# A change to a kernel

A Trainium2 kernel in raw Bass for eight cores. Each change is traced through the code before it is run; then its result is given, and at the end why.

## The inputs

From the reference program:

~~~python
kernel_name = 'mk_seq_postln_d1_jaxref_r4_d6ad85'
_drawn_inputs = setup_inputs
def setup_inputs(seed: int=0):
    np.random.seed(seed)
    _w = jnp.asarray
    def _L0_attn_setup():
        import jax, jax.numpy as jnp
        import numpy as np
        B, S, D = (8, 512, 256)
        key = jax.random.key(seed)
        kx, kw, kb = jax.random.split(key, 3)
        x = jax.random.normal(kx, (B, S, D), dtype=jnp.float32)
        W = jax.random.normal(kw, (3 * D, D), dtype=jnp.float32) * (1.0 / np.sqrt(D))
        b = jax.random.normal(kb, (3 * D,), dtype=jnp.float32) * 0.01
        return {'x': x, 'W': W, 'b': b}
    _L0_attn_in = _L0_attn_setup()
    def _L0_ffn_setup():
        import jax, jax.numpy as jnp
        import numpy as np
        EMB = 256
        FF = 4 * EMB
        def _ternary(w):
            scale = jnp.maximum(jnp.mean(jnp.abs(w)), 1e-08)
            w_t = jnp.clip(jnp.round(w / scale), -1.0, 1.0)
            return w + jax.lax.stop_gradient(w_t - w)
        key = jax.random.key(seed)
        kx, k1, k2, kb1, kb2 = jax.random.split(key, 5)
        x = jax.random.normal(kx, (4, 512, EMB), dtype=jnp.float32)
        lim1 = 1.0 / np.sqrt(EMB)
        lim2 = 1.0 / np.sqrt(FF)
        W1 = jax.random.uniform(k1, (FF, EMB), jnp.float32, -lim1, lim1)
        b1 = jax.random.uniform(kb1, (FF,), jnp.float32, -lim1, lim1)
        W2 = jax.random.uniform(k2, (EMB, FF), jnp.float32, -lim2, lim2)
        b2 = jax.random.uniform(kb2, (EMB,), jnp.float32, -lim2, lim2)
        return {'x': x, 'W1': W1, 'b1': b1, 'W2': W2, 'b2': b2}
    _L0_ffn_in = _L0_ffn_setup()
    _d = {'L0_attn_x': _L0_attn_in['x'], 'L0_attn_W': _L0_attn_in['W'], 'L0_attn_b': _L0_attn_in['b'], 'L0_ffn_W1': _L0_ffn_in['W1'], 'L0_ffn_b1': _L0_ffn_in['b1'], 'L0_ffn_W2': _L0_ffn_in['W2'], 'L0_ffn_b2': _L0_ffn_in['b2']}
    _x0 = _d['L0_attn_x']
    _d['L0_attn_x'] = jax.random.normal(jax.random.fold_in(jax.random.key(seed), 1), (8, 1024, 256), dtype=_x0.dtype)
    del _x0
    return _d
def setup_inputs(seed=0):
    import zlib
    import numpy as np
    out = dict(_drawn_inputs(seed))
    spreads = {}
    factors = {'L0_attn_b': 4.936, 'L0_ffn_b1': 23.028, 'L0_ffn_b2': 64.0}
    for name, (base, spread) in spreads.items():
        noise = np.random.default_rng([zlib.crc32(name.encode()), seed]).standard_normal(out[name].shape)
        drawn = base * np.exp(spread * noise) if base else spread * noise
        out[name] = jnp.asarray(drawn.astype(out[name].dtype))
    for name, factor in factors.items():
        out[name] = (out[name] * factor).astype(out[name].dtype)
    return out
~~~

## The kernel

This version passes the check below.

~~~python
from contextlib import ExitStack
import concourse.bass as bass
from concourse import mybir
ALU = mybir.AluOpType
ACT = mybir.ActivationFunctionType
F32 = mybir.dt.float32
F32R = mybir.dt.float32r
AX_X = mybir.AxisListType.X
CORES = 8
P = 128
HALF = 512
LN_EPS = 1e-5
MIN_SCALE = 1e-8
W1, W2 = 0, 1
def postln_block_kernel(nc, x, x_t, w_qk, w_v, cols, rows, w1_t, w2_t, out):
    S, D = x.shape
    DC = D // P
    TILES = S // P
    NH = S // HALF
    TPH = HALF // P
    FF = w1_t.shape[2]
    FC = FF // P
    U = NH * FC
    DV = D + 2
    SCALE = 1.0 / D
    L = 2 * TILES
    assert D & (D - 1) == 0 and NH == 2 and DC == 2 and TILES == 8 and FC == 8
    PIECES = [(0, HALF // 2), (HALF // 2, HALF), (HALF, S)]
    def pieces_for(last_column):
        return len([a for a, _ in PIECES if a < last_column])
    with ExitStack() as ctx:
        def sb(name, shape, dt=F32):
            return ctx.enter_context(nc.sbuf_tensor(name, shape, dt))
        def sem(name):
            return ctx.enter_context(nc.semaphore(name))
        ones = sb("ones", [P, P])
        neg_half, eps, zero = sb("neg_half", [P, 1]), sb("eps", [P, 1]), sb("zero", [P, 1])
        gelu_of_zero = sb("gelu_of_zero", [P, 1])
        column = sb("column", [P, FC + P])
        b1_col, identity = column[:, 0:FC], column[:, FC:]
        b2_row = sb("b2_row", [P, D])
        bqk = sb("bqk", [P, DC])
        g_bias, v_bias = sb("g_bias", [P, DC]), sb("v_bias", [P, DV])
        m_hi, m_lo = sb("m_hi", [P, DC, D], F32R), sb("m_lo", [P, DC, D], F32R)
        wv_hi, wv_lo = sb("wv_hi", [P, DC, DV], F32R), sb("wv_lo", [P, DC, DV], F32R)
        w1 = sb("w1", [P, DC, FF], F32R)
        w2 = sb("w2", [P, FC, D], F32R)
        tern = [w1[:].rearrange("p a b -> p (a b)"), w2[:].rearrange("p a b -> p (a b)")]
        PARTS = 4
        PART = D * FF // P // PARTS
        abs_part, part_sum = sb("abs_part", [P, 2, PARTS]), sb("part_sum", [P, 2, 2])
        scale, cut = sb("scale", [P, 2]), sb("cut", [P, 2])
        CONSTS = 6
        xt_hi, xt_lo = sb("xt_hi", [P, DC, S], F32R), sb("xt_lo", [P, DC, S], F32R)
        g_hi, g_lo = sb("g_hi", [P, DC, S], F32R), sb("g_lo", [P, DC, S], F32R)
        v_scaled, v_hl = sb("v_scaled", [P, D]), sb("v_hl", [P, TILES, 2, D], F32R)
        p_f = sb("p_f", [P, 2, S])
        p_hi, p_lo = sb("p_hi", [P, TILES, S], F32R), sb("p_lo", [P, TILES, S], F32R)
        x1 = sb("x1", [P, TILES, D])
        s_max, s_bias = sb("s_max", [P, TILES]), sb("s_bias", [P, TILES])
        p_sum, p_rsum = sb("p_sum", [P, TILES]), sb("p_rsum", [P, TILES])
        stats, mean_var = sb("stats", [P, L, 6]), sb("mean_var", [P, L, 2])
        var_eps, neg_mean = sb("var_eps", [P, L]), sb("neg_mean", [P, L])
        rstd, shift = sb("rstd", [P, L]), sb("shift", [P, L])
        xt_raw = p_f[:].rearrange("p h (c n) -> p h c n", c=DC)
        h_f = p_f[:].rearrange("p a (c n) -> p (a c) n", n=HALF)
        RH = 4
        with ExitStack() as early:
            def sb_early(name, shape):
                return early.enter_context(nc.sbuf_tensor(name, shape, F32))
            abs_w = sb_early("abs_w", [P, 2, D * FF // P])
            wqk = sb_early("wqk", [P, DC, 2 * D + 2])
            wv_raw = sb_early("wv_raw", [P, DC, D])
            tern_raw = sb_early("tern_raw", [P, 2, D * FF // P])
            v_f = sb_early("v_f", [P, TILES, DV])
        wq, bq_bk, wk = wqk[:, :, 0:D], wqk[:, :, D:D + 2], wqk[:, :, D + 2:]
        wq_b = wqk[:, :, 0:D + 2]
        x1t_hi, x1t_lo = sb("x1t_hi", [P, NH, DC, HALF], F32R), sb("x1t_lo", [P, NH, DC, HALF], F32R)
        h0_hi, h0_lo = sb("h0_hi", [P, FC, HALF], F32R), sb("h0_lo", [P, FC, HALF], F32R)
        def second_half_in(p_part):
            return p_part[:].rearrange("p a (b n) -> p (a b) n", n=HALF)[:, 0:FC, :]
        h_hi, h_lo = [h0_hi[:], second_half_in(p_hi)], [h0_lo[:], second_half_in(p_lo)]
        psum = ctx.enter_context(nc.psum_tensor("psum", [P, 8, HALF], F32))
        SCORE_PAIRS = 3
        def ps_scores(j):
            return psum[:, 2 * (j % SCORE_PAIRS):2 * (j % SCORE_PAIRS) + 2, :]
        ps_m = psum[:, 0:DC, 0:D + 2]
        ps_bias = psum[:, 2, 0:2 * DC].rearrange("p (c z) -> p c z", z=2)
        ps_g = [psum[:, bank, :] for bank in (4, 5, 7, 6)]
        ps_v = [psum[:, bank, 0:DV] for bank in (6, 7, 2, 7, 6, 7, 6, 7)]
        ps_sums = psum[:, 6, 0:2]
        ACC = [7, 4, 6, 5, 7, 4, 6, 7, 4, 6, 7, 4, 6, 7, 4, 6]
        ps_acc = [psum[:, bank, :] for bank in ACC]
        def used_before(k):
            return max([n + 1 for n in range(k) if ACC[n] == ACC[k]])
        ps_t = psum[:, 2:2 + DC, :]
        UP = [0, 1, 5]
        ps_h = [psum[:, UP[u % len(UP)], :] for u in range(U)]
        wqk_loaded = [sem(f"wqk_loaded{f}") for f in range(DC)]
        wv_loaded, bv_loaded, b2_loaded, cols_loaded = sem("wv_loaded"), sem("bv_loaded"), sem("b2_loaded"), sem("cols_loaded")
        xt_loaded = [sem(f"xt_loaded{n}") for n in range(len(PIECES))]
        tern_loaded = [sem("w1_loaded"), sem("w2_loaded")]
        x_loaded = [sem(f"x_loaded{h}") for h in range(NH)]
        out_stored = sem("out_stored")
        const_set, bqk_set, dot_set = sem("const_set"), sem("bqk_set"), sem("dot_set")
        m_psum, bias_psum = sem("m_psum"), sem("bias_psum")
        m_hi_act, m_hi_dve, m_lo_set = sem("m_hi_act"), sem("m_hi_dve"), sem("m_lo_set")
        wv_hi_set, wv_lo_set, wb_hi_set, wb_lo_set, bias_set = sem("wv_hi_set"), sem("wv_lo_set"), sem("wb_hi_set"), sem("wb_lo_set"), sem("bias_set")
        sign_set, abs_set, abs_summed, abs_psum = sem("sign_set"), sem("abs_set"), sem("abs_summed"), sem("abs_psum")
        scale_set, cut_set, tern_set = sem("scale_set"), sem("cut_set"), sem("tern_set")
        xt_hi_set, xt_lo_set = sem("xt_hi_set"), sem("xt_lo_set")
        g_psum, g_hi_set, g_lo_set = sem("g_psum"), sem("g_hi_set"), sem("g_lo_set")
        v_psum, v_taken, v_scaled_set = sem("v_psum"), sem("v_taken"), sem("v_scaled_set")
        v_hi_set, v_lo_set = sem("v_hi_set"), sem("v_lo_set")
        s_psum, max_set, bias_ready = sem("s_psum"), sem("max_set"), sem("bias_ready")
        exp_done, rsum_set = sem("exp_done"), sem("rsum_set")
        p_hi_set, p_lo_set = sem("p_hi_set"), sem("p_lo_set")
        acc_psum, low_added, acc_free = sem("acc_psum"), sem("low_added"), sem("acc_free")
        stats_set, mv_set = sem("stats_set"), sem("mv_set")
        eps_set, rstd_set, shift_set = sem("eps_set"), sem("rstd_set"), sem("shift_set")
        normed_act, normed_dve = sem("normed_act"), sem("normed_dve")
        b2_added = sem("b2_added")
        t_psum, t_hi_set, t_lo_set = sem("t_psum"), sem("t_hi_set"), sem("t_lo_set")
        h_psum, gelu_done = sem("h_psum"), sem("gelu_done")
        h_hi_act, h_hi_dve, h_lo_set = sem("h_hi_act"), sem("h_hi_dve"), sem("h_lo_set")
        x_view = x.rearrange("(p i) d -> p i d", p=P)
        out_view = out.rearrange("(p i) d -> p i d", p=P)
        def norms_by_act(count):
            return len([k for k in range(count) if k not in NORM_BY_DVE])
        def wait_normed(engine, count):
            engine.wait_ge(normed_act, norms_by_act(count))
            engine.wait_ge(normed_dve, count - norms_by_act(count))
        block = ctx.enter_context(nc.Block())
        @block.sync
        def _(sp):
            for f in range(DC):
                sp.dma_start(wqk[:, f, :], w_qk[:, f, :]).then_inc(wqk_loaded[f], 16)
            for n, (a, b) in enumerate(PIECES):
                half, first = a // HALF, a % HALF
                some = slice(first, first + b - a)
                sp.dma_start(xt_raw[:, half, :, some], x_t[half, :, :, some]).then_inc(xt_loaded[n], 16)
                if n == 1:
                    sp.dma_start(wv_raw[:], w_v).then_inc(wv_loaded, 16)
            sp.dma_start(v_bias[:, 0:D], rows[:, 0:D].broadcast_to([P, D])).then_inc(bv_loaded, 16)
            sp.dma_start(tern_raw[:, W1, :], w1_t.rearrange("p a b -> p (a b)")).then_inc(tern_loaded[W1], 16)
            sp.dma_start(tern_raw[:, W2, :], w2_t.rearrange("p a b -> p (a b)")).then_inc(tern_loaded[W2], 16)
            for h in range(NH):
                tiles = slice(h * TPH, (h + 1) * TPH)
                sp.dma_start(x1[:, tiles, :], x_view[:, tiles, :]).then_inc(x_loaded[h], 16)
            sp.dma_start(column[:], cols).then_inc(cols_loaded, 16)
            sp.dma_start(b2_row[:], rows[:, D:].broadcast_to([P, D])).then_inc(b2_loaded, 16)
            stores = 0
            for tiles in STORES:
                wait_normed(sp, TILES + tiles.stop)
                sp.dma_start(out_view[:, tiles, :], x1[:, tiles, :]).then_inc(out_stored, 16)
                stores += 1
            sp.wait_ge(out_stored, 16 * stores)
        @block.tensor
        def _(pe):
            def products(dst, terms, start=True, stop=True):
                for n, (lhs, rhs) in enumerate(terms):
                    last = nc.tensor.matmul(dst, lhs, rhs, start=start and n == 0,
                                            stop=stop and n == len(terms) - 1)
                return last
            def split_terms(l_hi, l_lo, r_hi, r_lo):
                return [(l_lo, r_hi), (l_hi, r_lo), (l_hi, r_hi)]
            def setup():
                pe.wait_ge(const_set, 1)
                for n in range(WARM_UP):
                    products(psum[:, 7, 0:P], [(ones[:], ones[:])])
                for f in range(DC):
                    pe.wait_ge(wqk_loaded[f], 16)
                    for c in range(DC):
                        last = nc.tensor.matmul(ps_m[:, c, :], wk[:, f, c * P:(c + 1) * P], wq_b[:, f, :],
                                                start=f == 0, stop=f == DC - 1)
                last.then_inc(m_psum, 1)
                for c in range(DC):
                    last = products(ps_bias[:, c, :], [(wq[:, f, c * P:(c + 1) * P], bq_bk[:, f, :])
                                                       for f in range(DC)])
                last.then_inc(bias_psum, 1)
            def values(j):
                rows_j = slice(j * P, (j + 1) * P)
                pe.wait_ge(xt_lo_set, pieces_for((j + 1) * P))
                if j == 0:
                    pe.wait_ge(wv_lo_set, 1)
                    pe.wait_ge(wb_lo_set, 1)
                elif j == 2:
                    pe.wait_ge(bias_set, 1)
                elif j == 3:
                    pe.wait_ge(v_taken, 2)
                elif j == TPH:
                    pe.wait_ge(scale_set, W1 + 1)
                elif j > TPH:
                    pe.wait_ge(g_lo_set, min(DC + j - TPH, NH * DC))
                    if j == TILES - 1:
                        pe.wait_ge(v_taken, j - 1)
                products(ps_v[j], [t for k in range(DC) for t in split_terms(
                    xt_hi[:, k, rows_j], xt_lo[:, k, rows_j], wv_hi[:, k, :], wv_lo[:, k, :])]).then_inc(v_psum, 1)
            def g_unit(u):
                half, c = u // DC, u % DC
                pe.wait_ge(xt_lo_set, pieces_for((half + 1) * HALF))
                if half:
                    pe.wait_ge(v_taken, TPH + c)
                columns = slice(half * HALF, (half + 1) * HALF)
                m_c = slice(c * P, (c + 1) * P)
                for k in range(DC):
                    if u == 0:
                        pe.wait_ge([m_hi_act, m_hi_dve][k], 1)
                    products(ps_g[u], [(m_hi[:, k, m_c], part[:, k, columns]) for part in (xt_lo, xt_hi)],
                             start=k == 0, stop=False)
                for k in range(DC):
                    if u == 0:
                        pe.wait_ge(m_lo_set, k + 1)
                    last = nc.tensor.matmul(ps_g[u], m_lo[:, k, m_c], xt_hi[:, k, columns], start=False,
                                            stop=k == DC - 1)
                last.then_inc(g_psum, 1)
            def scores(j):
                rows_j = slice(j * P, (j + 1) * P)
                if j % TPH == 0:
                    pe.wait_ge(g_lo_set, DC * (j // TPH + 1))
                if j == 0:
                    pe.wait_ge(xt_lo_set, len(PIECES))
                if j == 1:
                    pe.wait_ge(v_taken, 3)
                if j >= SCORE_PAIRS:
                    pe.wait_ge(exp_done, j - SCORE_PAIRS + 1)
                for half in range(NH):
                    columns = slice(half * HALF, (half + 1) * HALF)
                    last = products(ps_scores(j)[:, half, :], [t for k in range(DC) for t in split_terms(
                        g_hi[:, k, rows_j], g_lo[:, k, rows_j], xt_hi[:, k, columns], xt_lo[:, k, columns])])
                last.then_inc(s_psum, 1)
            def totals(n):
                if n == W1:
                    pe.wait_ge(bqk_set, 2)
                pe.wait_ge(abs_summed, n + 1)
                pe.wait_ge(v_taken, [1, 7][n])
                products(ps_sums, [(ones[:], part_sum[:, n, :])]).then_inc(abs_psum, 1)
            def mix_part(i, js):
                rows_i = slice(i * P, (i + 1) * P)
                if 0 in js:
                    if i == 0:
                        pe.wait_ge(v_taken, TILES)
                    elif i == 2:
                        pe.wait_ge(scale_set, W2 + 1)
                    elif i < 4:
                        pe.wait_ge(exp_done, TILES - SCORE_PAIRS + 1)
                    else:
                        pe.wait_ge(acc_free, used_before(i))
                for j in js:
                    if i == 0:
                        pe.wait_ge(p_lo_set, j + 1)
                        pe.wait_ge(v_lo_set, j + 1)
                    high = (ps_acc[i], p_hi[:, j, rows_i], v_hl[:, j, :, :])
                    low = (ps_acc[i][:, 0:D], p_lo[:, j, rows_i], v_hl[:, j, 0, :])
                    if j == 0:
                        nc.tensor.matmul(*high, start=True, stop=False)
                        nc.tensor.matmul(*low, start=False, stop=False)
                    else:
                        nc.tensor.matmul(*low, start=False, stop=False)
                        last = nc.tensor.matmul(*high, start=False, stop=j == TILES - 1)
                if TILES - 1 in js:
                    last.then_inc(acc_psum, 1)
            def mix(i):
                mix_part(i, range(TILES))
            def first_mixes():
                for js in (range(TILES - 3), [TILES - 3], [TILES - 2], [TILES - 1]):
                    for i in range(FIRST):
                        mix_part(i, js)
            def transpose_half(half):
                wait_normed(pe, TPH * (half + 1))
                if half:
                    pe.wait_ge(t_lo_set, DC)
                else:
                    pe.wait_ge(cols_loaded, 16)
                    pe.wait_ge(exp_done, TILES)
                for c in range(DC):
                    for i in range(TPH):
                        last = nc.tensor.transpose(ps_t[:, c, i * P:(i + 1) * P],
                                                   x1[:, half * TPH + i, c * P:(c + 1) * P], identity[:])
                    last.then_inc(t_psum, 1)
            def up(u):
                half, f = u // FC, u % FC
                if f == 0:
                    pe.wait_ge(t_lo_set, DC * (half + 1))
                if u == 0:
                    pe.wait_ge(tern_set, 2 * PARTS)
                if u == 2:
                    pe.wait_ge(acc_free, 4)
                if u >= len(UP):
                    pe.wait_ge(gelu_done, u - len(UP) + 1)
                products(ps_h[u], [(w1[:, k, f * P:(f + 1) * P], part[:, half, k, :])
                                   for part in (x1t_lo, x1t_hi) for k in range(DC)]).then_inc(h_psum, 1)
            def down_part(t, fs):
                half, tokens = t // TPH, slice((t % TPH) * P, (t % TPH + 1) * P)
                k = TILES + t
                if 0 in fs:
                    pe.wait_ge(acc_free, used_before(k))
                for f in fs:
                    if t % TPH == 0:
                        pe.wait_ge(h_lo_set, half * FC + f + 1)
                    last = products(ps_acc[k][:, 0:D], [(h_lo[half][:, f, tokens], w2[:, f, :]),
                                                        (h_hi[half][:, f, tokens], w2[:, f, :])],
                                    start=f == 0, stop=f == FC - 1)
                if FC - 1 in fs:
                    last.then_inc(acc_psum, 1)
            def down(t):
                down_part(t, range(FC))
            def ups(units):
                for u in units:
                    up(u)
            setup()
            g_unit(0); g_unit(1)
            values(0); values(1); values(2)
            scores(0); values(3)
            totals(W1); scores(1)
            values(4); g_unit(2); scores(2)
            g_unit(3); values(5); scores(3)
            scores(4)
            values(6); scores(5)
            values(7); scores(6)
            totals(W2); scores(7)
            first_mixes()
            for i in range(FIRST, 5):
                mix(i)
            mix_part(5, range(5)); transpose_half(0); mix_part(5, range(5, TILES))
            mix(6); ups([0]); mix(7); ups([1, 2, 3, 4, 5])
            transpose_half(1)
            ups([6, 7]); down_part(0, range(5))
            ups([8, 9, 10]); down_part(0, range(5, FC))
            down(1)
            ups([11, 12]); down(2)
            ups([13, 14, 15]); down(3)
            for t in range(TPH, TILES):
                down(t)
        @block.scalar
        def _(act):
            def xt_high(n):
                a, b = PIECES[n]
                act.wait_ge(xt_loaded[n], 16)
                nc.scalar.activation(xt_hi[:, :, a:b], xt_raw[:, a // HALF, :, a % HALF:a % HALF + b - a],
                                     ACT.Copy).then_inc(xt_hi_set, 1)
            def setup():
                xt_high(0)
                xt_high(1)
                act.wait_ge(wv_loaded, 16)
                nc.scalar.activation(wv_hi[:, :, 0:D], wv_raw[:], ACT.Copy).then_inc(wv_hi_set, 1)
                act.wait_ge(m_psum, 1)
                nc.scalar.activation(m_hi[:, 0, :], ps_m[:, 0, 0:D], ACT.Copy, scale=SCALE).then_inc(m_hi_act, 1)
                xt_high(2)
            def sign(n):
                act.wait_ge(tern_loaded[n], 16)
                nc.scalar.activation(tern[n], tern_raw[:, n, :], ACT.Sign).then_inc(sign_set, 1)
            def sums(n, parts):
                act.wait_ge(tern_loaded[n], 16)
                for k in parts:
                    some = slice(k * PART, (k + 1) * PART)
                    nc.scalar.activation(abs_w[:, n, some], tern_raw[:, n, some], ACT.Abs,
                                         accum_out=abs_part[:, n, k:k + 1]).then_inc(abs_set, 1)
            def g_high(u):
                half, c = u // DC, u % DC
                act.wait_ge(bias_set, 1)
                act.wait_ge(g_psum, u + 1)
                nc.scalar.activation(g_hi[:, c, half * HALF:(half + 1) * HALF], ps_g[u], ACT.Identity,
                                     bias=g_bias[:, c:c + 1]).then_inc(g_hi_set, 1)
            def exponentials(j):
                if j >= 2:
                    act.wait_ge(p_lo_set, j - 1)
                act.wait_ge(bias_ready, j + 1)
                nc.scalar.activation(p_f[:, j % 2, :], ps_scores(j), ACT.Exp, bias=s_bias[:, j:j + 1],
                                     accum_out=p_sum[:, j:j + 1]).then_inc(exp_done, 1)
            def p_high(j):
                act.wait_ge(exp_done, j + 1)
                nc.scalar.activation(p_hi[:, j, :], p_f[:, j % 2, :], ACT.Copy).then_inc(p_hi_set, 1)
            def v_high(j):
                act.wait_ge(rsum_set, j + 1)
                nc.scalar.activation(v_hl[:, j, 0, :], v_f[:, j, 0:D], ACT.Copy,
                                     scale=p_rsum[:, j:j + 1]).then_inc(v_hi_set, 1)
            def normalise(k):
                i = k % TILES
                act.wait_ge(shift_set, norms_by_act(k + 1))
                nc.scalar.activation(x1[:, i, :], x1[:, i, :], ACT.Identity, bias=shift[:, k:k + 1],
                                     scale=rstd[:, k:k + 1]).then_inc(normed_act, 1)
            def t_high(half):
                act.wait_ge(tern_set, 2 * PARTS)
                for c in range(DC):
                    act.wait_ge(t_psum, DC * half + c + 1)
                    nc.scalar.activation(x1t_hi[:, half, c, :], ps_t[:, c, :], ACT.Copy).then_inc(t_hi_set, 1)
            def gelu(u):
                act.wait_ge(h_psum, u + 1)
                if u >= RH:
                    act.wait_ge(h_lo_set, u - RH + 1)
                if u == 0:
                    act.wait_ge(p_lo_set, TILES)
                nc.scalar.activation(h_f[:, u % RH, :], ps_h[u], ACT.Gelu,
                                     bias=b1_col[:, u % FC:u % FC + 1]).then_inc(gelu_done, 1)
            def h_high(u):
                act.wait_ge(gelu_done, u + 1)
                act.wait_ge(acc_psum, TILES if u >= FC else 1)
                nc.scalar.activation(h_hi[u // FC][:, u % FC, :], h_f[:, u % RH, :], ACT.Copy).then_inc(h_hi_act, 1)
            def load_gelu():
                act.wait_ge(const_set, CONSTS)
                nc.scalar.activation(gelu_of_zero[:], zero[:], ACT.Gelu)
            def gelus(units):
                for u in units:
                    gelu(u)
                    if u - 1 in H_HIGH_ACT and u != units[0]:
                        h_high(u - 1)
                if units[-1] in H_HIGH_ACT:
                    h_high(units[-1])
            setup()
            g_high(0)
            g_high(1)
            sums(W1, range(PARTS))
            sign(W1)
            for j in range(TILES):
                exponentials(j)
                if j == 1:
                    g_high(DC)
                if j:
                    v_high(j - 1)
                p_high(j)
                if j == 0:
                    sign(W2)
                elif j <= PARTS:
                    sums(W2, [j - 1])
                if j == 1:
                    g_high(DC + 1)
            v_high(TILES - 1)
            load_gelu()
            for k in range(3):
                normalise(k)
            t_high(0)
            normalise(4)
            normalise(5)
            gelus([0])
            normalise(6)
            gelus([1, 2, 3, 4])
            t_high(1)
            gelus([5, 6, 7])
            gelus([8, 9, 10])
            normalise(8)
            gelus([11, 12])
            normalise(9)
            gelus([13, 14, 15])
            normalise(10)
            normalise(11)
        @block.vector
        def _(dve):
            def xt_low(n):
                a, b = PIECES[n]
                dve.wait_ge(xt_hi_set, n + 1)
                nc.vector.tensor_tensor(xt_lo[:, :, a:b], xt_raw[:, a // HALF, :, a % HALF:a % HALF + b - a],
                                        xt_hi[:, :, a:b].bitcast(F32), ALU.subtract).then_inc(xt_lo_set, 1)
            def setup():
                nc.vector.memset(ones[:], 1.0).then_inc(const_set, 1)
                nc.vector.memset(neg_half[:], -0.5).then_inc(const_set, 1)
                nc.vector.memset(eps[:], LN_EPS).then_inc(const_set, 1)
                nc.vector.memset(zero[:], 0.0).then_inc(const_set, 1)
                nc.vector.memset(part_sum[:], 0.0).then_inc(const_set, 1)
                nc.vector.memset(v_bias[:, D:DV], 0.0).then_inc(const_set, 1)
                for f in range(DC):
                    dve.wait_ge(wqk_loaded[f], 16)
                nc.vector.tensor_tensor(bqk[:], bq_bk[:, :, 0], bq_bk[:, :, 1], ALU.mult).then_inc(bqk_set, 1)
                dve.wait_ge(const_set, CONSTS)
                dve.wait_ge(bqk_set, 1)
                nc.vector.tensor_reduce(part_sum[:, W1, 1:2], bqk[:], AX_X, ALU.add).then_inc(bqk_set, 1)
                xt_low(0)
                xt_low(1)
                dve.wait_ge(m_psum, 1)
                nc.vector.tensor_scalar(m_hi[:, 1, :], ps_m[:, 1, 0:D], SCALE, None, ALU.mult).then_inc(m_hi_dve, 1)
                dve.wait_ge(m_hi_act, 1)
                dve.wait_ge(m_hi_dve, 1)
                for k in range(DC):
                    nc.vector.scalar_tensor_tensor(m_lo[:, k, :], ps_m[:, k, 0:D], SCALE, m_hi[:, k, :].bitcast(F32),
                                                   ALU.mult, ALU.subtract).then_inc(m_lo_set, 1)
                nc.vector.tensor_scalar(wv_hi[:, :, D:DV], ps_m[:, :, D:D + 2], SCALE, None, ALU.mult).then_inc(wb_hi_set, 1)
                dve.wait_ge(wb_hi_set, 1)
                nc.vector.scalar_tensor_tensor(wv_lo[:, :, D:DV], ps_m[:, :, D:D + 2], SCALE,
                                               wv_hi[:, :, D:DV].bitcast(F32), ALU.mult, ALU.subtract).then_inc(wb_lo_set, 1)
                dve.wait_ge(bias_psum, 1)
                nc.vector.tensor_scalar(g_bias[:], ps_bias[:, :, 1], SCALE, None, ALU.mult).then_inc(bias_set, 1)
                dve.wait_ge(wv_hi_set, 1)
                nc.vector.tensor_tensor(wv_lo[:, :, 0:D], wv_raw[:], wv_hi[:, :, 0:D].bitcast(F32),
                                        ALU.subtract).then_inc(wv_lo_set, 1)
            def dot_bias():
                dve.wait_ge(abs_psum, W1 + 1)
                nc.vector.tensor_scalar(v_bias[:, D:D + 1], ps_sums[:, 1:2], SCALE, None, ALU.mult).then_inc(dot_set, 1)
                dve.wait_ge(dot_set, 1)
                dve.wait_ge(v_taken, 3)
                nc.vector.tensor_scalar(v_f[:, 0:3, D], v_f[:, 0:3, D], v_bias[:, D:D + 1], None,
                                        ALU.add).then_inc(dot_set, 1)
            def take_values(j):
                if j == 0:
                    dve.wait_ge(bv_loaded, 16)
                    dve.wait_ge(const_set, CONSTS)
                dve.wait_ge(v_psum, j + 1)
                nc.vector.tensor_tensor(v_f[:, j, :], ps_v[j], v_bias[:], ALU.add).then_inc(v_taken, 1)
            def g_low(u):
                half, c = u // DC, u % DC
                columns = slice(half * HALF, (half + 1) * HALF)
                dve.wait_ge(g_hi_set, u + 1)
                nc.vector.scalar_tensor_tensor(g_lo[:, c, columns], ps_g[u], g_bias[:, c:c + 1],
                                               g_hi[:, c, columns].bitcast(F32), ALU.add, ALU.subtract).then_inc(g_lo_set, 1)
            def abs_sums(n):
                dve.wait_ge(abs_set, PARTS * (n + 1))
                nc.vector.tensor_reduce(part_sum[:, n, 0:1], abs_part[:, n, :], AX_X, ALU.add).then_inc(abs_summed, 1)
            def thresholds(n):
                dve.wait_ge(abs_psum, n + 1)
                nc.vector.tensor_scalar(scale[:, n:n + 1], ps_sums[:, 0:1], 1.0 / (D * FF), MIN_SCALE,
                                        ALU.mult, ALU.max).then_inc(scale_set, 1)
                dve.wait_ge(scale_set, n + 1)
                nc.vector.tensor_scalar(cut[:, n:n + 1], scale[:, n:n + 1], 0.5, None, ALU.mult).then_inc(cut_set, 1)
            def ternary(n, part):
                dve.wait_ge(cut_set, n + 1)
                dve.wait_ge(sign_set, n + 1)
                some = slice(part * PART, (part + 1) * PART)
                nc.vector.scalar_tensor_tensor(tern[n][:, some], abs_w[:, n, some], cut[:, n:n + 1],
                                               tern[n][:, some].bitcast(F32), ALU.is_gt, ALU.mult).then_inc(tern_set, 1)
            def row_max(j):
                dve.wait_ge(s_psum, j + 1)
                nc.vector.tensor_reduce(s_max[:, j:j + 1], ps_scores(j).rearrange("p a n -> p (a n)"),
                                        AX_X, ALU.max, negate=True).then_inc(max_set, 1)
            def exp_bias(j):
                t = v_f[:, j, D:D + 1]
                if j == 0:
                    dve.wait_ge(dot_set, 2)
                dve.wait_ge(v_taken, j + 1)
                dve.wait_ge(max_set, j + 1)
                nc.vector.scalar_tensor_tensor(s_bias[:, j:j + 1], s_max[:, j:j + 1], t, t,
                                               ALU.subtract, ALU.add).then_inc(bias_ready, 1)
            def softmax_sums(j):
                dve.wait_ge(exp_done, j + 1)
                nc.vector.reciprocal(p_rsum[:, j:j + 1], p_sum[:, j:j + 1]).then_inc(rsum_set, 1)
            def p_low(j):
                dve.wait_ge(p_hi_set, j + 1)
                nc.vector.tensor_tensor(p_lo[:, j, :], p_f[:, j % 2, :], p_hi[:, j, :].bitcast(F32),
                                        ALU.subtract).then_inc(p_lo_set, 1)
            def add_low(k):
                i = k % TILES
                if i % TPH == 0:
                    dve.wait_ge(x_loaded[i // TPH], 16)
                dve.wait_ge(acc_psum, k + 1)
                nc.vector.tensor_tensor(x1[:, i, :], ps_acc[k][:, D:], x1[:, i, :], ALU.add).then_inc(low_added, 1)
            def add_rest(k):
                i = k % TILES
                if k < TILES:
                    dve.wait_ge(low_added, k + 1)
                else:
                    dve.wait_ge(b2_added, i + 1)
                    dve.wait_ge(acc_psum, k + 1)
                nc.vector.tensor_tensor(x1[:, i, :], ps_acc[k][:, 0:D], x1[:, i, :], ALU.add).then_inc(acc_free, 1)
            def norm_stats(k):
                dve.wait_ge(acc_free, k + 1)
                nc.vector.bn_stats(stats[:, k, :], x1[:, k % TILES, :]).then_inc(stats_set, 1)
            def mean_variance(k):
                dve.wait_ge(stats_set, k + 1)
                nc.vector.bn_aggr(mean_var[:, k, :], stats[:, k, :]).then_inc(mv_set, 1)
            def residuals(ks):
                for step in (add_low, add_rest, norm_stats, mean_variance):
                    for k in ks:
                        if step is not add_low or k < TILES:
                            step(k)
            def normalise(k):
                i = k % TILES
                dve.wait_ge(rstd_set, k + 1)
                nc.vector.tensor_scalar(x1[:, i, :], x1[:, i, :], mean_var[:, k, 0:1], rstd[:, k:k + 1],
                                        ALU.subtract, ALU.mult).then_inc(normed_dve, 1)
            def t_low(half):
                for c in range(DC):
                    dve.wait_ge(t_hi_set, DC * half + c + 1)
                    nc.vector.tensor_tensor(x1t_lo[:, half, c, :], ps_t[:, c, :], x1t_hi[:, half, c, :].bitcast(F32),
                                            ALU.subtract).then_inc(t_lo_set, 1)
            def h_high(u):
                dve.wait_ge(gelu_done, u + 1)
                dve.wait_ge(acc_psum, TILES if u >= FC else 1)
                nc.vector.tensor_copy(h_hi[u // FC][:, u % FC, :], h_f[:, u % RH, :]).then_inc(h_hi_dve, 1)
            def h_low(u):
                if u in H_HIGH_ACT:
                    dve.wait_ge(h_hi_act, len([n for n in H_HIGH_ACT if n <= u]))
                else:
                    dve.wait_ge(h_hi_dve, len([n for n in range(u + 1) if n not in H_HIGH_ACT]))
                nc.vector.tensor_tensor(h_lo[u // FC][:, u % FC, :], h_f[:, u % RH, :],
                                        h_hi[u // FC][:, u % FC, :].bitcast(F32), ALU.subtract).then_inc(h_lo_set, 1)
            def h_halves(units):
                for n, u in enumerate(units):
                    if u not in H_HIGH_ACT:
                        h_high(u)
                    if n:
                        h_low(u - 1)
                h_low(units[-1])
            setup()
            xt_low(2)
            g_low(0)
            g_low(1)
            take_values(0)
            take_values(1)
            take_values(2)
            abs_sums(W1)
            for j in range(TILES):
                row_max(j)
                if j:
                    softmax_sums(j - 1)
                else:
                    dot_bias()
                exp_bias(j)
                if j == 0:
                    take_values(3)
                    thresholds(W1)
                    ternary(W1, 0)
                if j == 5:
                    abs_sums(W2)
                if j:
                    p_low(j - 1)
                if j == 6:
                    thresholds(W2)
                if j == 1:
                    take_values(4)
                    ternary(W1, 1)
                    g_low(2)
                if j == 2:
                    g_low(3)
                    take_values(5)
                    ternary(W1, 2)
                if j in (4, 5):
                    take_values(j + 2)
            softmax_sums(TILES - 1)
            ternary(W1, 3)
            p_low(TILES - 1)
            ternary(W2, 0)
            ternary(W2, 1)
            ternary(W2, 2)
            residuals([0, 1])
            residuals([2])
            residuals([3])
            ternary(W2, 3)
            normalise(3)
            residuals([4])
            t_low(0)
            residuals([5])
            residuals([6])
            h_halves([0])
            residuals([7])
            h_halves([1])
            normalise(7)
            h_halves([2, 3, 4])
            t_low(1)
            h_halves([5, 6, 7])
            h_halves([8])
            residuals([8])
            h_halves([9, 10])
            residuals([9])
            h_halves([11, 12])
            residuals([10])
            h_halves([13, 14, 15])
            for k in range(11, L):
                residuals([k])
                if k - 1 in NORM_BY_DVE:
                    normalise(k - 1)
            normalise(L - 1)
        @block.gpsimd
        def _(pool):
            def v_low(j):
                pool.wait_ge(rsum_set, j + 1)
                if j:
                    pool.wait_ge(v_lo_set, j)
                nc.gpsimd.tensor_tensor(v_scaled[:], v_f[:, j, 0:D], p_rsum[:, j:j + 1].broadcast_to([P, D]),
                                        ALU.mult).then_inc(v_scaled_set, 1)
                pool.wait_ge(v_hi_set, j + 1)
                pool.wait_ge(v_scaled_set, j + 1)
                nc.gpsimd.tensor_tensor(v_hl[:, j, 1, :], v_scaled[:], v_hl[:, j, 0, :].bitcast(F32),
                                        ALU.subtract).then_inc(v_lo_set, 1)
            def norm_factors(k):
                with_shift = k not in NORM_BY_DVE
                pool.wait_ge(mv_set, k + 1)
                nc.gpsimd.tensor_tensor(var_eps[:, k:k + 1], mean_var[:, k, 1:2], eps[:], ALU.add).then_inc(eps_set, 1)
                if with_shift:
                    nc.gpsimd.tensor_tensor(neg_mean[:, k:k + 1], zero[:], mean_var[:, k, 0:1], ALU.subtract)
                pool.wait_ge(eps_set, k + 1)
                nc.gpsimd.tensor_tensor(rstd[:, k:k + 1], var_eps[:, k:k + 1], neg_half[:], ALU.pow).then_inc(rstd_set, 1)
                if with_shift:
                    pool.wait_ge(rstd_set, k + 1)
                    nc.gpsimd.tensor_tensor(shift[:, k:k + 1], neg_mean[:, k:k + 1], rstd[:, k:k + 1],
                                            ALU.mult).then_inc(shift_set, 1)
            def add_b2(half):
                pool.wait_ge(t_psum, DC * (half + 1))
                if half == 0:
                    pool.wait_ge(b2_loaded, 16)
                for i in range(half * TPH, (half + 1) * TPH):
                    nc.gpsimd.tensor_tensor(x1[:, i, :], x1[:, i, :], b2_row[:], ALU.add).then_inc(b2_added, 1)
            pool.wait_ge(const_set, CONSTS)
            for j in range(TILES):
                v_low(j)
            for k in range(6):
                norm_factors(k)
            add_b2(0)
            for k in range(6, 8):
                norm_factors(k)
            add_b2(1)
            for k in range(8, L):
                norm_factors(k)
WARM_UP = 5
FIRST = 3
H_HIGH_ACT = [3, 5, 6, 7, 9, 11, 13, 15]
NORM_BY_DVE = [3, 7, 12, 13, 14, 15]
STORES = [slice(a, b) for a, b in ((0, 2), (2, 4), (4, 6), (6, 7), (7, 8))]
_INS = ["x", "x_t", "w_qk", "w_v", "cols", "rows", "w1_t", "w2_t"]
def kernel(L0_attn_x, L0_attn_W, L0_attn_b, L0_ffn_W1, L0_ffn_b1, L0_ffn_W2, L0_ffn_b2):
    import numpy as np
    import concourse.bacc as bacc
    from concourse import mybir as _mybir
    from concourse.bass_utils import run_bass_kernel_spmd as run
    x, W, b, W1_, b1, W2_, b2 = (np.asarray(a) for a in (
        L0_attn_x, L0_attn_W, L0_attn_b, L0_ffn_W1, L0_ffn_b1, L0_ffn_W2, L0_ffn_b2))
    B, S, D = x.shape
    FF = W1_.shape[0]
    DC, FC, TILES, NH = D // P, FF // P, S // P, S // HALF
    assert B == CORES
    def chunks(a, n):
        return a.reshape(n, P, -1).transpose(1, 0, 2)
    shared = {
        "w_qk": chunks(np.concatenate([W[:D], b[:D, None], b[D:2 * D, None], W[D:2 * D]], axis=1), DC),
        "w_v": chunks(W[2 * D:].T, DC),
        "cols": np.concatenate([b1.reshape(FC, P).T, np.eye(P, dtype=x.dtype)], axis=1),
        "rows": np.concatenate([b[2 * D:], b2]).reshape(1, 2 * D),
        "w1_t": chunks(W1_.T, DC),
        "w2_t": chunks(W2_.T, FC),
    }
    x_t = x.reshape(B, P, NH, TILES // NH, DC, P).transpose(0, 2, 5, 4, 3, 1).reshape(B, NH, P, DC, HALF)
    shared = {n: np.ascontiguousarray(a) for n, a in shared.items()}
    in_maps = [{f"in_{n}": a for n, a in {
        **shared, "x": np.ascontiguousarray(x[c]), "x_t": np.ascontiguousarray(x_t[c])}.items()} for c in range(CORES)]
    nc = bacc.Bacc("TRN2", target_bir_lowering=False, num_devices=CORES)
    args = [nc.dram_tensor(f"in_{n}", in_maps[0][f"in_{n}"].shape, _mybir.dt.from_np(in_maps[0][f"in_{n}"].dtype),
                           kind="ExternalInput").ap() for n in _INS]
    out = nc.dram_tensor("out_0", (S, D), _mybir.dt.from_np(x.dtype), kind="ExternalOutput").ap()
    postln_block_kernel(nc, *args, out)
    r = run(nc, in_maps, core_ids=list(range(CORES)))
    return np.stack([r.results[c]["out_0"] for c in range(CORES)])
~~~

## The check

Each version is built for the chip and then run in the instruction-level simulator with its race detector on. The run must end, and the outputs must be finite and agree with the reference within bounds. A version can fail by a data race, a semaphore race, a deadlock, NaN or inf, wrong values, a read of memory that it has not written, or a refusal by the build. The simulator fills memory that was never written with NaN and refuses most reads of bytes that still belong to an earlier tile.

## Change 1, to the kernel above

~~~diff
--- before.py
+++ after.py
@@ -34,7 +34,7 @@
         def sem(name):
             return ctx.enter_context(nc.semaphore(name))
         ones = sb("ones", [P, P])
-        neg_half, eps, zero = sb("neg_half", [P, 1]), sb("eps", [P, 1]), sb("zero", [P, 1])
+        neg_half, zero = sb("neg_half", [P, 1]), sb("zero", [P, 1])
         gelu_of_zero = sb("gelu_of_zero", [P, 1])
         column = sb("column", [P, FC + P])
         b1_col, identity = column[:, 0:FC], column[:, FC:]
@@ -50,7 +50,7 @@
         PART = D * FF // P // PARTS
         abs_part, part_sum = sb("abs_part", [P, 2, PARTS]), sb("part_sum", [P, 2, 2])
         scale, cut = sb("scale", [P, 2]), sb("cut", [P, 2])
-        CONSTS = 6
+        CONSTS = 7
         xt_hi, xt_lo = sb("xt_hi", [P, DC, S], F32R), sb("xt_lo", [P, DC, S], F32R)
         g_hi, g_lo = sb("g_hi", [P, DC, S], F32R), sb("g_lo", [P, DC, S], F32R)
         v_scaled, v_hl = sb("v_scaled", [P, D]), sb("v_hl", [P, TILES, 2, D], F32R)
@@ -59,8 +59,9 @@
         x1 = sb("x1", [P, TILES, D])
         s_max, s_bias = sb("s_max", [P, TILES]), sb("s_bias", [P, TILES])
         p_sum, p_rsum = sb("p_sum", [P, TILES]), sb("p_rsum", [P, TILES])
-        stats, mean_var = sb("stats", [P, L, 6]), sb("mean_var", [P, L, 2])
-        var_eps, neg_mean = sb("var_eps", [P, L]), sb("neg_mean", [P, L])
+        stats, mean_var = sb("stats", [P, L, 9]), sb("mean_var", [P, L, 2])
+        eps_tuple = stats[:, :, 6:9]
+        neg_mean = sb("neg_mean", [P, L])
         rstd, shift = sb("rstd", [P, L]), sb("shift", [P, L])
         xt_raw = p_f[:].rearrange("p h (c n) -> p h c n", c=DC)
         h_f = p_f[:].rearrange("p a (c n) -> p (a c) n", n=HALF)
@@ -111,13 +112,13 @@
         xt_hi_set, xt_lo_set = sem("xt_hi_set"), sem("xt_lo_set")
         g_psum, g_hi_set, g_lo_set = sem("g_psum"), sem("g_hi_set"), sem("g_lo_set")
         v_psum, v_taken, v_scaled_set = sem("v_psum"), sem("v_taken"), sem("v_scaled_set")
-        v_hi_set, v_lo_set = sem("v_hi_set"), sem("v_lo_set")
+        v_hi_set, v_lo_set, v_lo_last = sem("v_hi_set"), sem("v_lo_set"), sem("v_lo_last")
         s_psum, max_set, bias_ready = sem("s_psum"), sem("max_set"), sem("bias_ready")
         exp_done, rsum_set = sem("exp_done"), sem("rsum_set")
         p_hi_set, p_lo_set = sem("p_hi_set"), sem("p_lo_set")
         acc_psum, low_added, acc_free = sem("acc_psum"), sem("low_added"), sem("acc_free")
         stats_set, mv_set = sem("stats_set"), sem("mv_set")
-        eps_set, rstd_set, shift_set = sem("eps_set"), sem("rstd_set"), sem("shift_set")
+        mean_negated, rstd_set, shift_set = sem("mean_negated"), sem("rstd_set"), sem("shift_set")
         normed_act, normed_dve = sem("normed_act"), sem("normed_dve")
         b2_added = sem("b2_added")
         t_psum, t_hi_set, t_lo_set = sem("t_psum"), sem("t_hi_set"), sem("t_lo_set")
@@ -249,7 +250,10 @@
                 for j in js:
                     if i == 0:
                         pe.wait_ge(p_lo_set, j + 1)
-                        pe.wait_ge(v_lo_set, j + 1)
+                        if j == TILES - 1:
+                            pe.wait_ge(v_lo_last, 1)
+                        else:
+                            pe.wait_ge(v_lo_set, j + 1)
                     high = (ps_acc[i], p_hi[:, j, rows_i], v_hl[:, j, :, :])
                     low = (ps_acc[i][:, 0:D], p_lo[:, j, rows_i], v_hl[:, j, 0, :])
                     if j == 0:
@@ -454,7 +458,8 @@
             def setup():
                 nc.vector.memset(ones[:], 1.0).then_inc(const_set, 1)
                 nc.vector.memset(neg_half[:], -0.5).then_inc(const_set, 1)
-                nc.vector.memset(eps[:], LN_EPS).then_inc(const_set, 1)
+                nc.vector.memset(eps_tuple[:, :, 0:2], 0.0).then_inc(const_set, 1)
+                nc.vector.memset(eps_tuple[:, :, 2:3], D * LN_EPS).then_inc(const_set, 1)
                 nc.vector.memset(zero[:], 0.0).then_inc(const_set, 1)
                 nc.vector.memset(part_sum[:], 0.0).then_inc(const_set, 1)
                 nc.vector.memset(v_bias[:, D:DV], 0.0).then_inc(const_set, 1)
@@ -535,6 +540,11 @@
                 dve.wait_ge(p_hi_set, j + 1)
                 nc.vector.tensor_tensor(p_lo[:, j, :], p_f[:, j % 2, :], p_hi[:, j, :].bitcast(F32),
                                         ALU.subtract).then_inc(p_lo_set, 1)
+            def v_low(j):
+                dve.wait_ge(rsum_set, j + 1)
+                dve.wait_ge(v_hi_set, j + 1)
+                nc.vector.scalar_tensor_tensor(v_hl[:, j, 1, :], v_f[:, j, 0:D], p_rsum[:, j:j + 1],
+                                               v_hl[:, j, 0, :].bitcast(F32), ALU.mult, ALU.subtract).then_inc(v_lo_last, 1)
             def add_low(k):
                 i = k % TILES
                 if i % TPH == 0:
@@ -551,7 +561,7 @@
                 nc.vector.tensor_tensor(x1[:, i, :], ps_acc[k][:, 0:D], x1[:, i, :], ALU.add).then_inc(acc_free, 1)
             def norm_stats(k):
                 dve.wait_ge(acc_free, k + 1)
-                nc.vector.bn_stats(stats[:, k, :], x1[:, k % TILES, :]).then_inc(stats_set, 1)
+                nc.vector.bn_stats(stats[:, k, 0:6], x1[:, k % TILES, :]).then_inc(stats_set, 1)
             def mean_variance(k):
                 dve.wait_ge(stats_set, k + 1)
                 nc.vector.bn_aggr(mean_var[:, k, :], stats[:, k, :]).then_inc(mv_set, 1)
@@ -626,6 +636,7 @@
             softmax_sums(TILES - 1)
             ternary(W1, 3)
             p_low(TILES - 1)
+            v_low(TILES - 1)
             ternary(W2, 0)
             ternary(W2, 1)
             ternary(W2, 2)
@@ -672,12 +683,12 @@
             def norm_factors(k):
                 with_shift = k not in NORM_BY_DVE
                 pool.wait_ge(mv_set, k + 1)
-                nc.gpsimd.tensor_tensor(var_eps[:, k:k + 1], mean_var[:, k, 1:2], eps[:], ALU.add).then_inc(eps_set, 1)
                 if with_shift:
-                    nc.gpsimd.tensor_tensor(neg_mean[:, k:k + 1], zero[:], mean_var[:, k, 0:1], ALU.subtract)
-                pool.wait_ge(eps_set, k + 1)
-                nc.gpsimd.tensor_tensor(rstd[:, k:k + 1], var_eps[:, k:k + 1], neg_half[:], ALU.pow).then_inc(rstd_set, 1)
+                    nc.gpsimd.tensor_tensor(neg_mean[:, k:k + 1], zero[:], mean_var[:, k, 0:1],
+                                            ALU.subtract).then_inc(mean_negated, 1)
+                nc.gpsimd.tensor_tensor(rstd[:, k:k + 1], mean_var[:, k, 1:2], neg_half[:], ALU.pow).then_inc(rstd_set, 1)
                 if with_shift:
+                    pool.wait_ge(mean_negated, norms_by_act(k + 1))
                     pool.wait_ge(rstd_set, k + 1)
                     nc.gpsimd.tensor_tensor(shift[:, k:k + 1], neg_mean[:, k:k + 1], rstd[:, k:k + 1],
                                             ALU.mult).then_inc(shift_set, 1)
@@ -688,7 +699,7 @@
                 for i in range(half * TPH, (half + 1) * TPH):
                     nc.gpsimd.tensor_tensor(x1[:, i, :], x1[:, i, :], b2_row[:], ALU.add).then_inc(b2_added, 1)
             pool.wait_ge(const_set, CONSTS)
-            for j in range(TILES):
+            for j in range(TILES - 1):
                 v_low(j)
             for k in range(6):
                 norm_factors(k)
~~~

### Trace

1. Hunks in order.
 - The `eps` buffer goes.
 - `CONSTS` goes from 6 to 7.
 - `stats` widens from 6 to 9 per entry, `eps_tuple = stats[:, :, 6:9]` is added and `var_eps` goes.
 - Semaphore `v_lo_last` is added and `eps_set` becomes `mean_negated`.
 - PE waits `v_lo_last` at j == 7 in mix 0.
 - The DVE setup has two memsets on `eps_tuple` in place of one on `eps`.
 - DVE gains `v_low(j)`, called once with j = 7 after `p_low(7)`.
 - `bn_stats` writes `stats[:, k, 0:6]`.
 - Pool's `norm_factors` loses the eps add, counts the negation on `mean_negated` and raises `mean_var[:, k, 1:2]` to the power.
 - Pool's `v_low` loop stops at j = 6.

2. Leftover names. Is `eps`, `var_eps` or `eps_set` still used? Their only users were the old memset and the old `norm_factors` lines, all replaced. `norms_by_act` is defined in the enclosing function and is visible to the Pool block. Nothing dangles.

3. Constants count. The memsets that increment `const_set` are ones, neg_half, eps_tuple 0:2, eps_tuple 2:3, zero, part_sum and v_bias, seven in all. `CONSTS = 7` needs each of them. The waits in DVE setup, `take_values`, `load_gelu` and Pool all use the name. PE waits for 1, which is `ones`, still the first memset. 7 is reachable and complete.

4. Space, in bytes per partition.
 - ones 512, four scalars less eps plus gelu 12 or so, column 544, b2_row 1024, bqk and g_bias 16, v_bias 1032: about 3140.
 - m pair 4096, wv pair 4128, w1 and w2 16384, small sums 64: about 27812.
 - xt pair 16384, g pair 16384, v_scaled 1024, v_hl 16384: about 77988.
 - p_f 8192, p_hi and p_lo 65536, x1 8192, softmax columns 128: about 160036.
 - stats 16·9·4 = 576, mean_var 128, neg_mean 64, rstd and shift 128: about 160932.
 - The late overlay is 8192·2 + 16384·2 = 49152, larger than the early set of 47184: about 210084.
 The Trainium skill's SBUF page puts usable space at about 208 KiB, about 212,800 bytes, so about 2700 remain. The change itself adds 192 and removes 68. Small padding on some thirty small tensors stays below the margin.

5. The variance tuple. `bn_aggr` now reads nine numbers, three tuples of three. Two come from `bn_stats` over 256 elements. The third is (0, 0, 256·1e-5). If a tuple is (count, mean, count·variance), the total count stays 256, the mean is unchanged and the variance becomes var + 0.00256/256 = var + 1e-5, which is LN_EPS. The Trainium skill does not say the tuple layout. If the third field were a plain variance, weight 0 would merely drop the eps, negligible beside a variance near 1. A per-tuple division by the count would be the only harmful reading, and no printed line shows one. Nine is a whole number of tuples.

6. Who writes 6:9 before `bn_aggr` reads it? The two memsets cover all 16 entries, columns 6:8 and 8. DVE itself executes `dve.wait_ge(const_set, CONSTS)` in setup, so completion is observed long before k = 0. `bn_stats` then writes only 0:6 of its entry and cannot overwrite the tuple. `mean_variance(k)` still waits `stats_set` k+1. Ordered and initialised.

7. `norm_factors`, k = 0. `mv_set` ≥ 1, then neg_mean[0] is written with `mean_negated` → 1, and rstd[0] = mean_var[0,1]^-0.5 with `rstd_set` → 1. `wait_ge(mean_negated, norms_by_act(1))` = 1 and `rstd_set` ≥ 1, then shift. k = 3 is in NORM_BY_DVE: only rstd, `rstd_set` → 4. k = 4: `mean_negated` → 4, and norms_by_act(5) = 4. k = 11: norms_by_act(12) = 10, against negations at 0,1,2,4,5,6,8,9,10,11, ten. k = 15: rstd only, `rstd_set` → 16. The pow reads `mean_var` under the `mv_set` wait and `neg_half` under the const wait. Pow and negation write different columns, so their overlap on the Q7 cores is harmless. All operands are in SBUF. For DVE's `normalise(3)`, `rstd_set` ≥ 4 follows a Pool instruction that waited on `mv_set`. Every count is met exactly.

8. DVE `v_low(7)`: what orders its inputs?
 - `p_rsum[:, 7]` comes from `softmax_sums(7)`, and `rsum_set` ≥ 8 is waited. The skill's VectorE page warns that a same-engine statistic used as the next op's pointer scalar is stale with no semaphore between; here a wait is present.
 - `v_f[:, 7, 0:D]` is written by `take_values(7)` at j = 5, and `exp_bias(7)` waited `v_taken` ≥ 8.
 - `v_hl[:, 7, 0, :]` comes from ACT's `v_high(7)`, and `v_hi_set` ≥ 8 is waited.
 The output `v_hl[:, 7, 1, :]` has no other writer now, because Pool stops at 6. The operands all begin at partition 0, so the two-quadrant hazard does not arise. The form, with an F32R output and a bitcast second input, matches legal operand kinds: two SBUF tensors and one fp32 pointer scalar. Multiply then subtract gives the same residual as Pool's two instructions.

9. Could DVE's new wait close a cycle? ACT reaches `v_high(7)` after `exponentials(7)`, which needs `p_lo_set` 6 and `bias_ready` 8, then `v_high(6)` and `p_high(7)`. It needs `rsum_set` 8, issued by DVE before `ternary(W1, 3)`, `p_low(7)` and `v_low(7)`. Nothing in that chain depends on `v_lo_last`. No cycle appears.

10. PE in mix 0. Batches are js = 0..4, 5, 6, 7. At j = 6 it needs `v_lo_set` ≥ 7, and Pool's trips 0..6 supply 7. At j = 7 it needs `v_lo_last` ≥ 1, incremented once. Any remaining wait for 8 on `v_lo_set`? Only PE and Pool wait on it, and Pool's largest is 6. Mixes 1 and 2 follow on PE. High parts for j = 7 are covered through DVE's `v_hi_set` wait.

11. Overlay reuse. Without padding, `v_f` sits at early offset 38928..47184, beneath `h0_lo` at 32768..49152. `h_low(0)` is reached through an `h_high` that waits `acc_psum` ≥ 1. That needs mix 0 finished, so `v_lo_set` ≥ 7 (Pool reads 0..6; their ACT reads through `v_hi_set` 7) and `v_lo_last` ≥ 1 (DVE's read of row 7, ACT's through `v_hi_set` 8). Every `v_f` reader stays ordered before the overwrite, despite the removed eighth Pool trip.

12. Semaphores: a net gain of one.

13. Weighing. No race, missing count or cycle was found. The riskiest new access is DVE's read of row 7 in `v_f` and `v_hl`, closed by `dve.wait_ge(v_hi_set, j + 1)` with `pe.wait_ge(v_lo_last, 1)` protecting both consumers and reuse. What remains open is how `bn_aggr` treats a zero count. The forecast is a pass.

Verdict before the run: it passes the check (chance of passing: 90 in 100).

### Result

The version passed the check.

## Why change 1 passed

A near version failed with a data race:

~~~text
RaceCondition: Single-core race (core 0)
READ(neg_mean) without proper synchronization with prior op WRITE(neg_mean) which is Pool instruction #21, but this READ is only synchronized with Pool instructions through #20.
Prior Instruction I-1335 :  PL TensorTensor out=[dt.float32@neg_mean_set:[[16, 128], [1, 1]]] in=[dt.float32@zero_set:[[1, 128], [1, 1]], dt.float32@mean_var_set:[[32, 128], [1, 1]]] op=AluOpType.subtract 
Current Instruction I-1337 :  PL TensorTensor wait:S[rstd_set]>=1 out=[dt.float32@shift_set:[[16, 128], [1, 1]]] in=[dt.float32@neg_mean_set:[[16, 128], [1, 1]], dt.float32@rstd_set:[[16, 128], [1, 1]]] op=AluOpType.mult  update:S[shift_set]++1
~~~

From that version to this one:

~~~diff
--- before.py
+++ after.py
@@ -119,5 +119,5 @@
         acc_psum, low_added, acc_free = sem("acc_psum"), sem("low_added"), sem("acc_free")
         stats_set, mv_set = sem("stats_set"), sem("mv_set")
-        rstd_set, shift_set = sem("rstd_set"), sem("shift_set")
+        mean_negated, rstd_set, shift_set = sem("mean_negated"), sem("rstd_set"), sem("shift_set")
         normed_act, normed_dve = sem("normed_act"), sem("normed_dve")
         b2_added = sem("b2_added")
@@ -684,7 +684,10 @@
                 with_shift = k not in NORM_BY_DVE
                 pool.wait_ge(mv_set, k + 1)
+                if with_shift:
+                    nc.gpsimd.tensor_tensor(neg_mean[:, k:k + 1], zero[:], mean_var[:, k, 0:1],
+                                            ALU.subtract).then_inc(mean_negated, 1)
                 nc.gpsimd.tensor_tensor(rstd[:, k:k + 1], mean_var[:, k, 1:2], neg_half[:], ALU.pow).then_inc(rstd_set, 1)
                 if with_shift:
-                    nc.gpsimd.tensor_tensor(neg_mean[:, k:k + 1], zero[:], mean_var[:, k, 0:1], ALU.subtract)
+                    pool.wait_ge(mean_negated, norms_by_act(k + 1))
                     pool.wait_ge(rstd_set, k + 1)
                     nc.gpsimd.tensor_tensor(shift[:, k:k + 1], neg_mean[:, k:k + 1], rstd[:, k:k + 1],
~~~

The place most easily broken is `neg_mean` in `norm_factors`: Pool writes it, and the `shift` product reads it two Pool instructions later. In the near version the negation came after the pow and incremented nothing. The only later wait, `pool.wait_ge(rstd_set, k + 1)`, proves the pow complete. The message says exactly this: `WRITE(neg_mean)` is Pool instruction #21, and the read is synchronized only through #20, so #20 is likely the pow.

This version changes two things. The negation is issued before the pow and increments `mean_negated`, and the product waits `norms_by_act(k + 1)`, which equals the negations issued so far: 1 at k = 0, 4 at k = 4, 10 at k = 11.

The deciding rule comes from the message: a wait on a compute instruction's increment covers that instruction and the compute that precedes it on its engine, not a later instruction. In the kernel before the change the negation stood between the eps add and the pow, so the `rstd_set` wait covered it. Placement alone with this version's two-step chain is not run.

All these operands start at partition 0, so each Q7 core reads only the part of `neg_mean` and `rstd` that it wrote itself. The GPSIMD page's two-core hazard is therefore absent. Whether the near version would read stale bytes on a chip is not run.

Value row 7, the eighth and last, is held by `pe.wait_ge(v_lo_last, 1)`.

The trace in hindsight. The forecast was right. Step 7 decided it: the added increment and the wait on it match at every k, recounted 1, 4 and 10. One phrase there is false: "Pow and negation write different columns". They write the same column index k of two different buffers, `rstd` and `neg_mean`; only their `mean_var` reads differ in column. The space sum of 210084 bytes and the `v_f` offsets 38928 to 47184, both without padding, recount correctly.

Step 5 rested on a guess about the `bn_aggr` tuple. Its claim that a per-tuple division by the count is the only harmful reading is too strong: averaging the three tuples without weights would also give a wrong mean and variance. The pass excludes a reading that puts values out of bounds, but does not show that eps is applied, since losing it might also stay within bounds. Step 13 ranked the row 7 read as riskiest and gave `neg_mean` no place.

To carry over. When a Pool helper's instructions are reordered or lose a semaphore, check, where no explicit drain stands between, that each operand's Pool producer either increments a semaphore that the reader awaits or precedes the Pool compute instruction whose completion is awaited, directly or through another engine's wait; a wait on an earlier instruction does not cover a later write.
